# A change to a kernel

A Trainium2 kernel in Tile for eight cores. Each change is traced through the code before it is run; then its result is given, and at the end why.

## The inputs

From the reference program:

~~~python
kernel_name = 'mk_hybrid_d1_jaxref_r8_c8e238'
~~~

The reference program's inputs, by name, type and shape, before any split over the cores:

~~~text
L0_attn_a_x: bfloat16 [4, 512, 256]
L0_attn_a_W_Q: bfloat16 [16, 256, 128]
L0_attn_a_W_K: bfloat16 [16, 256, 128]
L0_attn_a_W_V: bfloat16 [16, 256, 128]
L0_attn_a_W_O: bfloat16 [16, 128, 256]
L0_attn_a_b_Q: bfloat16 [16, 128]
L0_attn_a_b_K: bfloat16 [16, 128]
L0_attn_a_b_V: bfloat16 [16, 128]
L0_attn_a_b_O: bfloat16 [256]
L0_attn_b_Wqa: bfloat16 [256, 64]
L0_attn_b_Wqb: bfloat16 [64, 3072]
L0_attn_b_Wkva: bfloat16 [256, 128]
L0_attn_b_Wkvb: bfloat16 [64, 4096]
L0_attn_b_Wout: bfloat16 [2048, 256]
L0_ffn_conv_w: bfloat16 [256, 2]
L0_ffn_Wq: bfloat16 [256, 128]
L0_ffn_Wk: bfloat16 [256, 128]
L0_ffn_Wv: bfloat16 [256, 256]
L0_ffn_Wg: bfloat16 [256, 256]
L0_ffn_router_w: bfloat16 [16, 16, 2]
L0_ffn_Wout: bfloat16 [256, 256]
~~~

## The kernel

This version passes the check below. Parts that the changes do not touch are left out, as marked.

~~~python
import contextlib
import numpy as np
import ml_dtypes
import concourse.bass as bass
from concourse import mybir
F32 = mybir.dt.float32
BF = mybir.dt.bfloat16
I32 = mybir.dt.int32
AF = mybir.ActivationFunctionType
ALU = mybir.AluOpType
AX = mybir.AxisListType
GROUP = [list(range(8))]
EPS = 1e-5
# ... lines 14 to 26 left out
def _tables():
    pos = np.arange(512, dtype=np.float64)
    th = 10000.0 ** (-2.0 * np.arange(32) / 64.0)
    ang = pos[:, None] * th[None, :]
    cos = np.repeat(np.cos(ang), 2, axis=1)
    sin = np.repeat(np.sin(ang), 2, axis=1)
    rope = np.zeros((8, 128, 2, 64), np.float32)
    for c in range(8):
        p = 8 * np.arange(64) + c
        rope[c, :64, 0] = cos[p].T
        rope[c, 64:, 0] = cos[p].T
        rope[c, :64, 1] = sin[p].T
        rope[c, 64:, 1] = sin[p].T
    mask = np.zeros((8, 128, 16), np.float32)
    for c in range(8):
        for k in range(128):
            for i in range(16):
                mask[c, k, i] = 1.0 if 8 * (k % 16) + k // 16 <= 8 * i + c else 0.0
    inv = 10000.0 ** (-np.arange(0, 8, 2) / 8.0)
    rel = np.zeros((128, 8), np.float32)
    for ch in range(128):
        f = inv[ch % 4]
        for d in range(4):
            rel[ch, d] = np.cos(d * f)
            rel[ch, 4 + d] = np.sin(d * f)
    ident = np.eye(128, dtype=np.float32)
    hs = np.zeros((128, 2, 128), np.float32)
    for q in range(128):
# ... lines 55 to 71 stand in the diff
    kp = 8 * (np.arange(128) % 16) + np.arange(128) // 16
    t_dmask = nc.inline_tensor((kp[:, None] <= kp[None, :]).astype(np.float32), name="t_dmask")
# ... lines 74 to 80 stand in the diff
        tc.sbuf_pool(name="small", bufs=4) as sp,
        tc.psum_pool(name="ps", bufs=8) as pp,
    ):
        def bank(shape, dt=F32):
            return pp.tile(shape, dt, name="bank", tag="bank")
        a_stack = contextlib.ExitStack()
        ap = a_stack.enter_context(tc.sbuf_pool(name="attn", bufs=1))
        wp = a_stack.enter_context(tc.sbuf_pool(name="attn_w", bufs=2))
        x_p = ap.tile([128, 4, 256], BF, name="x_p")
        for t in range(4):
            eng = (nc.sync, nc.scalar)[t % 2]
            eng.dma_start(out=x_p[:, t], in_=A("x")[0, 128 * t:128 * t + 128].rearrange("(i c) d -> c i d", c=8))
        idf = cp.tile([128, 128], F32, name="idf")
        idb = cp.tile([128, 128], BF, name="idb")
# ... lines 95 to 114 left out
        nc.sync.dma_start(out=bo_b[:], in_=A("b_O")[None, :].broadcast_to((128, 256)))
        nc.sync.dma_start(out=idf[:], in_=t_idf[:, :])
        fq = cp.tile([128, 2, 128], BF, name="fq")
        fk = cp.tile([128, 2, 128], BF, name="fk")
        fks = cp.tile([128, 2, 128], BF, name="fks")
        fv = cp.tile([128, 2, 256], BF, name="fv")
        fg = cp.tile([128, 2, 256], BF, name="fg")
        for w, nm in ((fq, "Wq"), (fk, "Wk"), (fv, "Wv"), (fg, "Wg")):
            nc.sync.dma_start(out=w[:], in_=Fi(nm).rearrange("(p c) e -> p c e", c=2))
        fo = cp.tile([128, 2, 256], BF, name="fo")
        nc.sync.dma_start(out=fo[:], in_=Fi("Wout").rearrange("(c p) f -> p c f", p=128))
        cwb = cp.tile([128, 2, 2], BF, name="cwb")
        nc.sync.dma_start(out=cwb[:], in_=Fi("conv_w").rearrange("(p c) k -> p c k", c=2))
        rwb = cp.tile([128, 256, 2], BF, name="rwb")
        nc.sync.dma_start(
            out=rwb[:].rearrange("p v k -> p (v k)"),
            in_=Fi("router_w").rearrange("h v k -> (h v k)")[None, :].broadcast_to((128, 512)),
# ... lines 132 to 141 stand in the diff
        nc.sync.dma_start(out=wkva[:], in_=B("Wkva").rearrange("(p c) r -> p c r", c=2))
        wqb = cp.tile([64, 16, 192], BF, name="wqb")
        nc.sync.dma_start(out=wqb[:], in_=B("Wqb").rearrange("r (h e) -> r h e", h=16))
        wkvb = cp.tile([64, 16, 256], BF, name="wkvb")
        nc.sync.dma_start(out=wkvb[:], in_=B("Wkvb").rearrange("r (h e) -> r h e", h=16))
        wob = cp.tile([128, 16, 256], BF, name="wob")
        nc.sync.dma_start(out=wob[:], in_=B("Wout").rearrange("(h e) f -> e h f", h=16))
# ... lines 149 to 160 stand in the diff
            nc.vector.tensor_scalar(ib[:], ib[:], -1.0, float(0x5F3759DF), ALU.mult, ALU.add)
            y = ib[:].bitcast(F32)
            for it in range(iters):
                o = dst if it == iters - 1 else y
                nc.vector.tensor_tensor(t[:], y, y, ALU.mult)
                nc.vector.scalar_tensor_tensor(t[:], t[:], -0.5, src, ALU.mult, ALU.mult)
                nc.vector.scalar_tensor_tensor(o, t[:], 1.5, y, ALU.add, ALU.mult)
        def layernorm(x3, xn3, P, n):
# ... lines 169 to 180 stand in the diff
        layernorm(x_p[:], xnf[:], 128, 4)
        xnh = ap.tile([128, 4, 256], BF, name="xnh")
        xnl = ap.tile([128, 4, 256], BF, name="xnl")
        xh = ap.tile([128, 2, 512], BF, name="xh")
        xl = ap.tile([128, 2, 512], BF, name="xl")
        for t in range(4):
            nc.scalar.copy(xnh[:, t], xnf[:, t])
            (nc.vector, nc.gpsimd)[t % 2].tensor_tensor(xnl[:, t], xnf[:, t], xnh[:, t], ALU.subtract)
        for src, dst, eng in ((xnh, xh, nc.scalar.copy), (xnl, xl, nc.vector.tensor_copy)):
            ps = bank([128, 2, 512], BF)
            for t in range(4):
                for c in range(2):
                    nc.tensor.transpose(ps[:, c, 128 * t:128 * t + 128], src[:, t, c::2], idb[:])
            eng(dst[:], ps[:])
        xs = (xh, xl)
        bT = cp.tile([128, 3, 8], F32, name="bT")
        psb = bank([128, 3, 8], BF)
# ... lines 198 to 206 left out
        def proj_qk(h):
            qh, ql, kh, kl = (wp.tile([128, 512], BF, name=nm) for nm in ("qh", "ql", "kh", "kl"))
            for w, n, hi, lo in ((wq, 0, qh, ql), (wk, 1, kh, kl)):
                ps = bank([128, 512])
# ... lines 211 to 218 left out
        def proj_v(g, t):
            ps = bank([128, 4, 128])
# ... lines 221 to 236 left out
        def scores(qh, ql, kh, kl):
# ... lines 238 to 240 left out
            at = 0
            for grp in spans:
                n0 = at
                ps = bank([128, 512])
# ... lines 245 to 260 left out
        def weighted(h, ph, pl):
            rc = sp.tile([128, 4], F32, name="rc")
# ... lines 263 to 281 left out
        def transp(h, znh, znl):
            pt = bank([128, 2, 4, 128], BF)
            for n, z in enumerate((znh, znl)):
                for q in range(4):
                    nc.tensor.transpose(pt[:, n, q], z[:, q], idb[:])
            nc.scalar.copy(zh[:, h], pt[:, 0])
            nc.vector.tensor_copy(zl[:, h], pt[:, 1])
        xr = ap.tile([128, 4, 256], F32, name="xr")
        bo2 = ap.tile([128, 256], F32, name="bo2")
        def bias_rows():
            ps = bank([128, 256])
            for h in range(8):
                nc.tensor.matmul(ps[:], lhsT=bvT[:, h:h + 1].broadcast_to((128, 128)), rhs=wo[:, h], start=(h == 0), stop=(h == 7))
            nc.vector.scalar_tensor_tensor(bo2[:], bo_b[:], 0.5, ps[:], ALU.mult, ALU.add)
            for t in range(4):
                nc.vector.scalar_tensor_tensor(xr[:, t], x_p[:, t], 0.5, bo2[:], ALU.mult, ALU.add)
        po = [None] * 4
        def outproj(heads):
            for q in range(4):
                if po[q] is None:
                    po[q] = bank([128, 256])
# ... lines 303 to 308 stand in the diff
            if it < 8:
                P[it] = scores(*qk.pop(it))
            if it < 7:
                qk[it + 1] = proj_qk(it + 1)
            if it == 0:
                for t in range(4):
                    proj_v(0, t)
            elif it < 5:
# ... lines 317 to 322 stand in the diff
                outproj(range(7))
            if it >= 2:
                transp(it - 2, *Z.pop(it - 2))
        outproj([7])
        snd = ap.tile([128, 4, 256], F32, name="snd", tag="xnf")
        for q in range(4):
            nc.vector.tensor_tensor(snd[:, q], po[q][:], xr[:, q], ALU.add)
        rcv = cp.tile([64, 8, 256], F32, name="rcv")
        with tc.collective(replica_groups=GROUP, shared_outs=[rcv[:]], sems=1) as cc:
# ... lines 332 to 377 stand in the diff
            ps = bank([128, 8, 64], BF)
            for h in range(8):
                nc.tensor.transpose(ps[:, h], wqb[:, 8 * g + h, 0:128], idb[:64, :64])
            nc.any.tensor_copy(wqT[:, 8 * g:8 * g + 8], ps[:])
        for g in range(4):
            ps = bank([128, 4, 2, 64], BF)
            for h in range(4):
                for s in range(2):
                    nc.tensor.transpose(ps[:, h, s], wkvb[:, 4 * g + h, 128 * s:128 * s + 128], idb[:64, :64])
            nc.any.tensor_copy(wkT[:, 4 * g:4 * g + 4], ps[:])
        wqn = cp.tile([64, 8, 2, 64], BF, name="wqn")
        for g in range(2):
            ps = bank([64, 8, 64])
            for h in range(8):
                nc.tensor.matmul(ps[:, h], lhsT=wqT[:, 8 * g + h], rhs=wkT[:, 8 * g + h, 0], start=True, stop=True)
            nc.any.tensor_copy(wqn[:, 4 * g:4 * g + 4].rearrange("p a b c -> p (a b) c"), ps[:])
        vo = cp.tile([128, 8, 256], BF, name="vo")
        for g in range(4):
            ps = bank([128, 2, 256])
            for m in range(2):
                for par in range(2):
                    h = 2 * (2 * g + m) + par
                    nc.tensor.matmul(ps[64 * par:64 * par + 64, m], lhsT=wkT[:, h, 1], rhs=wob[:, h], start=True, stop=True)
            nc.any.tensor_copy(vo[:, 2 * g:2 * g + 2], ps[:])
        wqp = cp.tile([64, 8, 2, 64], BF, name="wqp")
        wqs = cp.tile([64, 8, 2, 64], BF, name="wqs")
        wq4 = wqb[:].rearrange("p (a b) e -> p a b e", b=2)
        for par in range(2):
            src = wq4[:, :, par, 128:192]
            s2 = src.rearrange("p a (j two) -> p a j two", two=2)
            d2 = wqs[:, :, 1 - par].rearrange("p a (j two) -> p a j two", two=2)
            nc.gpsimd.tensor_copy(wqp[:, :, 1 - par], src)
            nc.gpsimd.tensor_scalar(d2[:, :, :, 0], s2[:, :, :, 1], -1.0, None, ALU.mult)
            nc.gpsimd.tensor_copy(d2[:, :, :, 1], s2[:, :, :, 0])
        wks = cp.tile([128, 2, 64], BF, name="wks")
        s2 = wkva[:, :, 64:128].rearrange("p c (j two) -> p c j two", two=2)
# ... lines 414 to 445 stand in the diff
            proj(pqk[:, 1], lambda c: fk[:, c])
# ... lines 447 to 573 stand in the diff
        pk2 = bank([128, 256])
        pq = bank([64, 256])
        for c in range(2):
# ... lines 577 to 581 left out
        kown = cp.tile([128, 4, 64], BF, name="kown")
        nc.scalar.copy(kown[0:64], pk[0:64].rearrange("p (t i) -> p t i", t=4))
        kt1 = wp.tile([128, 4, 64], F32, name="kt1")
# ... lines 585 to 591 stand in the diff
        k1 = cp.tile([128, 8, 4, 64], BF, name="k1")
        with tc.collective(replica_groups=GROUP, shared_outs=[k1[:]], sems=1) as cc:
            (sem,) = cc.sems
            inc = cc.remote_dma_broadcast_einops(k1[:], kown[:], remote_sem=sem, repeat="R p t i -> S p R t i")
# ... lines 596 to 672 stand in the diff
~~~

## The check

Each version is built for the chip and then run in the instruction-level simulator with its race detector on. The run must end, and the outputs must be finite and agree with the reference within bounds. A version can fail by a data race, a semaphore race, a deadlock, NaN or inf, wrong values, a read of memory that it has not written, or a refusal by the build. The simulator fills memory that was never written with NaN and refuses most reads of bytes that still belong to an earlier tile. Tile gives a tile its slot at its first write; tiles of one tag take their slots in the order in which the code first writes them, while other ready work may be reordered; a deadlock over slots is found when the kernel is built. The race detector takes semaphore waits and drains, with what follows from them, as order. Queue order serves between TensorE's matmuls and transposes, except in the row-tile case below; on another engine it does not order a compute instruction's write after an earlier compute instruction's read, whatever the distance. It also counts as data races, when nothing orders them, two engines on one PSUM bank and 32-partition quadrant, reads included; two matmuls from different row tiles of one tiling mode into one bank and quadrant; and two Pool instructions in which different Q7 cores both read or both write the same 16 partitions, the cores being counted from each operand's start partition. A wait on an engine's compute instruction covers its earlier compute instructions. Most reads of SBUF or PSUM bytes last written under another tensor's name are refused, padding included.

## Change 1, to the kernel above

~~~diff
--- before.py
+++ after.py
@@ -55,17 +55,25 @@
         for v in range(256):
             if q // 8 == v // 16:
                 hs[q, v // 128, v % 128] = 1.0
-    st = np.zeros((128, 2, 16), np.float32)
+    st = np.zeros((128, 2, 4, 64), np.float32)
+    eb = np.zeros((64, 4, 2, 128), np.float32)
     for v in range(256):
-        st[v % 128, v // 128, v // 16] = 1.0 / 16.0
-    return rope, mask, rel, ident, hs, st
+        for t in range(4):
+            st[v % 128, v // 128, t, 16 * t + v // 16] = 1.0 / 16.0
+            eb[16 * t + v // 16, t, v // 128, v % 128] = 1.0
+    lc = np.zeros((64, 65), np.float32)
+    for p in range(64):
+        for m in range(64):
+            lc[p, m] = 1.0 if p % 16 == m % 16 and p // 16 <= m // 16 else 0.0
+        lc[p, 64] = (p // 16 + 1) / 2.0
+    return rope, mask, rel, ident, hs, st, eb, lc
 def kernel(tc, ins, outs):
     nc = tc.nc
     A = lambda n: ins["L0_attn_a_" + n]
     B = lambda n: ins["L0_attn_b_" + n]
     Fi = lambda n: ins["L0_ffn_" + n]
     out = outs[0]
-    rope_np, mask_np, rel_np, ident_np, hs_np, st_np = _tables()
+    rope_np, mask_np, rel_np, ident_np, hs_np, st_np, eb_np, lc_np = _tables()
     bf = lambda a: a.astype(ml_dtypes.bfloat16)
     t_rope = nc.inline_tensor(rope_np, name="t_rope")
     t_mask = nc.inline_tensor(bf(mask_np), name="t_mask")
@@ -74,7 +82,9 @@
     t_rel = nc.inline_tensor(rel_np, name="t_rel")
     t_idf = nc.inline_tensor(ident_np, name="t_idf")
     t_idb = nc.inline_tensor(bf(ident_np), name="t_idb")
-    t_hs = nc.inline_tensor(bf(hs_np), name="t_hs")
+    t_hs = nc.inline_tensor(hs_np, name="t_hs")
+    t_eb = nc.inline_tensor(eb_np, name="t_eb")
+    t_lc = nc.inline_tensor(lc_np, name="t_lc")
     t_st = nc.inline_tensor(st_np, name="t_st")
     with (
         tc.sbuf_pool(name="const", bufs=1) as cp,
@@ -132,10 +142,14 @@
         )
         rel = cp.tile([128, 8], F32, name="rel")
         nc.sync.dma_start(out=rel[:], in_=t_rel[:, :])
-        hs = cp.tile([128, 2, 128], BF, name="hs")
+        hs = cp.tile([128, 2, 128], F32, name="hs")
         nc.sync.dma_start(out=hs[:], in_=t_hs[:, :, :])
-        st = cp.tile([128, 2, 16], F32, name="st")
-        nc.sync.dma_start(out=st[:], in_=t_st[:, :, :])
+        st = cp.tile([128, 2, 4, 64], F32, name="st")
+        nc.sync.dma_start(out=st[:], in_=t_st[:, :, :, :])
+        eb = cp.tile([64, 4, 2, 128], F32, name="eb")
+        nc.sync.dma_start(out=eb[:], in_=t_eb[:, :, :, :])
+        lc = cp.tile([64, 65], F32, name="lc")
+        nc.sync.dma_start(out=lc[:], in_=t_lc[:, :])
         wqa = cp.tile([128, 2, 64], BF, name="wqa")
         nc.sync.dma_start(out=wqa[:], in_=B("Wqa").rearrange("(p c) r -> p c r", c=2))
         wkva = cp.tile([128, 2, 128], BF, name="wkva")
@@ -149,12 +163,14 @@
         pid = nc.sync.partition_id()
         rope = cp.tile([128, 2, 64], F32, name="rope")
         nc.sync.dma_start(out=rope[:], in_=t_rope[bass.ds(pid, 1)].rearrange("o p k i -> (o p) k i"))
+        cosb = cp.tile([128, 64], BF, name="cosb")
+        nc.gpsimd.tensor_copy(cosb[:], rope[:, 0])
         mask = cp.tile([128, 16], BF, name="mask")
         nc.sync.dma_start(out=mask[:], in_=t_mask[bass.ds(pid, 1)].rearrange("o p i -> (o p) i"))
         warm = cp.tile([1, 1], F32, name="warm")
         nc.gpsimd.memset(warm[:], 0.0)
         nc.scalar.activation(warm[:], warm[:], AF.Exp)
-        def rsqrt(dst, src, shape, iters=3):
+        def rsqrt(dst, src, shape, iters=2):
             ib = sp.tile(shape, I32, name="rs_i", tag="rs_i%d" % shape[1])
             t = sp.tile(shape, F32, name="rs_t", tag="rs_t%d" % shape[1])
             nc.vector.tensor_scalar(ib[:], src.bitcast(I32), 1, None, ALU.logical_shift_right)
@@ -169,12 +185,11 @@
             s6 = sp.tile([P, n, 6], F32, name="s6", tag="s6")
             mv = sp.tile([P, n, 2], F32, name="mv", tag="mv")
             rs = sp.tile([P, n], F32, name="rs", tag="rs")
-            ve = sp.tile([P, n], F32, name="ve", tag="ve")
             for t in range(n):
                 nc.vector.bn_stats(s6[:, t], x3[:, t])
                 nc.vector.bn_aggr(mv[:, t], s6[:, t])
-            nc.vector.tensor_scalar(ve[:], mv[:, :, 1], EPS, None, ALU.add)
-            rsqrt(rs[:], ve[:], [P, n])
+                if t % 2:
+                    nc.gpsimd.tensor_scalar(rs[:, t - 1:t + 1], mv[:, t - 1:t + 1, 1], EPS, -0.5, ALU.add, ALU.pow)
             for t in range(n):
                 nc.vector.tensor_scalar(xn3[:, t], x3[:, t], mv[:, t, 0:1], rs[:, t:t + 1], ALU.subtract, ALU.mult)
         xnf = ap.tile([128, 4, 256], F32, name="xnf", tag="xnf")
@@ -303,6 +318,50 @@
                 for h in heads:
                     for zz in (zh, zl):
                         nc.tensor.matmul(po[q][:], lhsT=zz[:, h, q], rhs=wo[:, h], start=(h == 0 and zz is zh), stop=(h == 7 and zz is zl))
+        cw = cp.tile([128, 2, 2], F32, name="cw")
+        rd = cp.tile([128, 256], F32, name="rd")
+        wr = cp.tile([128, 2, 16], F32, name="wr")
+        wvc = cp.tile([128, 2, 256], F32, name="wvc")
+        vm = cp.tile([128, 2, 16], F32, name="vm")
+        wvh = cp.tile([128, 2, 256], BF, name="wvh")
+        wvl = cp.tile([128, 2, 256], BF, name="wvl")
+        wrh = cp.tile([128, 2, 16, 8], BF, name="wrh")
+        wrl = cp.tile([128, 2, 16, 8], BF, name="wrl")
+        wth = cp.tile([128, 2, 4, 64], BF, name="wth")
+        wtl = cp.tile([128, 2, 4, 64], BF, name="wtl")
+        fof = cp.tile([128, 2, 256], F32, name="fof")
+        lcb = cp.tile([64, 64], BF, name="lcb")
+        nc.gpsimd.memset(wth[:], 0.0)
+        nc.gpsimd.memset(wtl[:], 0.0)
+        def ffn_prep():
+            ks_src = fk[:].rearrange("p c (h two f) -> p c h two f", two=2, f=4)
+            ks_dst = fks[:].rearrange("p c (h two f) -> p c h two f", two=2, f=4)
+            for c in range(2):
+                nc.gpsimd.tensor_copy(ks_dst[:, c, :, 0], ks_src[:, c, :, 1])
+                nc.gpsimd.tensor_scalar(ks_dst[:, c, :, 1], ks_src[:, c, :, 0], -1.0, None, ALU.mult)
+            nc.vector.tensor_copy(cw[:], cwb[:])
+            nc.vector.tensor_copy(lcb[:], lc[:, 0:64])
+            nc.scalar.copy(fof[:], fo[:])
+            nc.vector.tensor_tensor(rd[:], rwb[:, :, 0], rwb[:, :, 1], ALU.subtract)
+            for c in range(2):
+                tmp = wvc[:, c]
+                nc.vector.tensor_tensor(tmp, fv[:, c], rd[:], ALU.mult)
+                nc.vector.tensor_reduce(wr[:, c], tmp.rearrange("p (h v) -> p h v", v=16), AX.X, ALU.add)
+                nc.vector.tensor_reduce(vm[:, c], fv[:, c].rearrange("p (h v) -> p h v", v=16), AX.X, ALU.add)
+                nc.vector.scalar_tensor_tensor(
+                    wvc[:, c].rearrange("p (h v) -> p h v", v=16),
+                    vm[:, c].unsqueeze(2).broadcast_to((128, 16, 16)), -1.0 / 16.0,
+                    fv[:, c].rearrange("p (h v) -> p h v", v=16), ALU.mult, ALU.add,
+                )
+            nc.vector.tensor_copy(wvh[:], wvc[:])
+            nc.gpsimd.tensor_tensor(wvl[:], wvc[:], wvh[:], ALU.subtract)
+            for c in range(2):
+                wb = wr[:, c].unsqueeze(2).broadcast_to((128, 16, 8))
+                nc.vector.tensor_copy(wrh[:, c], wb)
+                nc.vector.tensor_tensor(wrl[:, c], wb, wrh[:, c], ALU.subtract)
+                for t in range(4):
+                    nc.vector.tensor_copy(wth[:, c, t, 16 * t:16 * t + 16], wrh[:, c, :, 0])
+                    nc.vector.tensor_copy(wtl[:, c, t, 16 * t:16 * t + 16], wrl[:, c, :, 0])
         qk = {0: proj_qk(0)}
         P, Z = {}, {}
         for it in range(10):
@@ -317,6 +376,7 @@
                 proj_v(1, it - 1)
             elif it == 5:
                 bias_rows()
+                ffn_prep()
             if 1 <= it < 9:
                 Z[it - 1] = weighted(it - 1, *P.pop(it - 1))
             if it == 9:
@@ -332,46 +392,17 @@
             (sem,) = cc.sems
             inc = cc.remote_dma_broadcast_einops(rcv[:], snd[:], remote_sem=sem, rearrange="R (S p) q f -> S (q p) R f")
             cc.wait_inc(sem, inc, acquire=[rcv[:]])
-        x1 = cp.tile([64, 4, 256], F32, name="x1")
-        rv = rcv[:].rearrange("p (t k) f -> p t k f", k=2)
-        nc.vector.tensor_tensor(x1[:], rv[:, :, 0], rv[:, :, 1], ALU.add)
+        x1 = cp.tile([128, 2, 256], F32, name="x1")
+        rv = rcv[:].rearrange("p (a b k) f -> p a b k f", a=2, b=2)
+        nc.vector.tensor_tensor(x1[0:64, 0], rv[:, 0, 0, 0], rv[:, 0, 0, 1], ALU.add)
+        nc.vector.tensor_tensor(x1[64:128, 0], rv[:, 0, 1, 0], rv[:, 0, 1, 1], ALU.add)
+        nc.gpsimd.tensor_tensor(x1[64:128, 1], rv[:, 1, 1, 0], rv[:, 1, 1, 1], ALU.add)
+        nc.vector.tensor_tensor(x1[0:64, 1], rv[:, 1, 0, 0], rv[:, 1, 0, 1], ALU.add)
         a_stack.close()
         b_stack = contextlib.ExitStack()
         bp = b_stack.enter_context(tc.sbuf_pool(name="late", bufs=1))
         fp = b_stack.enter_context(tc.sbuf_pool(name="ffn_w", bufs=1))
         wp = b_stack.enter_context(tc.sbuf_pool(name="late_w", bufs=2))
-        ks_src = fk[:].rearrange("p c (h two f) -> p c h two f", two=2, f=4)
-        ks_dst = fks[:].rearrange("p c (h two f) -> p c h two f", two=2, f=4)
-        for c in range(2):
-            nc.gpsimd.tensor_copy(ks_dst[:, c, :, 0], ks_src[:, c, :, 1])
-            nc.gpsimd.tensor_scalar(ks_dst[:, c, :, 1], ks_src[:, c, :, 0], -1.0, None, ALU.mult)
-        cw = cp.tile([128, 2, 2], F32, name="cw")
-        nc.vector.tensor_copy(cw[:], cwb[:])
-        rd = cp.tile([128, 256], F32, name="rd")
-        nc.vector.tensor_tensor(rd[:], rwb[:, :, 0], rwb[:, :, 1], ALU.subtract)
-        wr = cp.tile([128, 2, 16], F32, name="wr")
-        wvc = cp.tile([128, 2, 256], F32, name="wvc")
-        vm = cp.tile([128, 2, 16], F32, name="vm")
-        for c in range(2):
-            tmp = wp.tile([128, 256], F32, name="wtmp")
-            nc.vector.tensor_tensor(tmp[:], fv[:, c], rd[:], ALU.mult)
-            nc.vector.tensor_reduce(wr[:, c], tmp[:].rearrange("p (h v) -> p h v", v=16), AX.X, ALU.add)
-            nc.vector.tensor_reduce(vm[:, c], fv[:, c].rearrange("p (h v) -> p h v", v=16), AX.X, ALU.add)
-            nc.vector.scalar_tensor_tensor(
-                wvc[:, c].rearrange("p (h v) -> p h v", v=16),
-                vm[:, c].unsqueeze(2).broadcast_to((128, 16, 16)), -1.0 / 16.0,
-                fv[:, c].rearrange("p (h v) -> p h v", v=16), ALU.mult, ALU.add,
-            )
-        wvh = cp.tile([128, 2, 256], BF, name="wvh")
-        wvl = cp.tile([128, 2, 256], BF, name="wvl")
-        nc.vector.tensor_copy(wvh[:], wvc[:])
-        nc.vector.tensor_tensor(wvl[:], wvc[:], wvh[:], ALU.subtract)
-        wrh = cp.tile([128, 2, 16, 8], BF, name="wrh")
-        wrl = cp.tile([128, 2, 16, 8], BF, name="wrl")
-        for c in range(2):
-            wb = wr[:, c].unsqueeze(2).broadcast_to((128, 16, 8))
-            nc.vector.tensor_copy(wrh[:, c], wb)
-            nc.vector.tensor_tensor(wrl[:, c], wb, wrh[:, c], ALU.subtract)
         wqT = cp.tile([128, 16, 64], BF, name="wqT")
         wkT = cp.tile([128, 16, 2, 64], BF, name="wkT")
         for g in range(2):
@@ -414,32 +445,30 @@
         d2 = wks[:].rearrange("p c (j two) -> p c j two", two=2)
         nc.gpsimd.tensor_scalar(d2[:, :, :, 0], s2[:, :, :, 1], -1.0, None, ALU.mult)
         nc.gpsimd.tensor_copy(d2[:, :, :, 1], s2[:, :, :, 0])
-        def ffn(xin, n):
-            xn = fp.tile([64, 4, 256], F32, name="f_xn")
-            layernorm(xin[:], xn[:], 64, 4)
-            pt = bank([128, 2, 4, 64])
-            for c in range(2):
-                for t in range(4):
-                    nc.tensor.transpose(pt[:, c, t], xn[:, t, c::2], idf[:64, :64])
-            a = fp.tile([128, 2, 4, 64], F32, name="f_a")
-            for c in range(2):
-                nc.scalar.activation(a[:, c], pt[:, c], AF.Identity, scale=cw[:, c, 1:2])
-                nc.vector.scalar_tensor_tensor(a[:, c, 1:4], pt[:, c, 0:3], cw[:, c, 0:1], a[:, c, 1:4], ALU.mult, ALU.add)
+        def ffn(xin, xout, last):
+            xn = fp.tile([128, 2, 256], F32, name="f_xn")
+            layernorm(xin[:], xn[:], 128, 2)
+            a = fp.tile([128, 2, 256], F32, name="f_a")
             u = fp.tile([128, 2, 256], F32, name="f_u")
-            av = a[:].rearrange("p c t i -> p c (t i)")
-            nc.scalar.activation(u[:], av, AF.Tanh, scale=0.5)
             hf = fp.tile([128, 2, 256], F32, name="f_hf")
-            nc.vector.scalar_tensor_tensor(hf[:], u[:], 1.0, av, ALU.add, ALU.mult)
             hh = fp.tile([128, 2, 256], BF, name="f_hh")
             hl = fp.tile([128, 2, 256], BF, name="f_hl")
-            nc.scalar.copy(hh[:], hf[:])
-            nc.vector.tensor_tensor(hl[:], hf[:], hh[:], ALU.subtract)
-            def proj(dst, w_hi, w_lo=None):
-                prods = [(w_hi, hh), (w_hi, hl)] + ([(w_lo, hh)] if w_lo is not None else [])
-                k, last = 0, 2 * len(prods) - 1
+            for c in range(2):
+                pt = bank([128, 256])
+                for t in range(2):
+                    nc.tensor.transpose(pt[:, 128 * t:128 * t + 128], xn[:, t, c::2], idf[:])
+                nc.scalar.activation(a[:, c], pt[:], AF.Identity, scale=cw[:, c, 1:2])
+                nc.vector.scalar_tensor_tensor(a[:, c, 64:256], pt[:, 0:192], cw[:, c, 0:1], a[:, c, 64:256], ALU.mult, ALU.add)
+                nc.scalar.activation(u[:, c], a[:, c], AF.Tanh, scale=0.5)
+                nc.vector.scalar_tensor_tensor(hf[:, c], u[:, c], 1.0, a[:, c], ALU.add, ALU.mult)
+                nc.scalar.copy(hh[:, c], hf[:, c])
+                nc.vector.tensor_tensor(hl[:, c], hf[:, c], hh[:, c], ALU.subtract)
+            def proj(dst, w_hi, w_lo=None, lo=True):
+                prods = [(w_hi, hh)] + ([(w_hi, hl)] if lo else []) + ([(w_lo, hh)] if w_lo is not None else [])
+                k, end = 0, 2 * len(prods) - 1
                 for c in range(2):
                     for w, x in prods:
-                        nc.tensor.matmul(dst, lhsT=w(c), rhs=x[:, c], start=(k == 0), stop=(k == last))
+                        nc.tensor.matmul(dst, lhsT=w(c), rhs=x[:, c], start=(k == 0), stop=(k == end))
                         k += 1
             pqk = bank([128, 2, 256])
             proj(pqk[:, 0], lambda c: fq[:, c])
@@ -447,127 +476,112 @@
             pks = bank([128, 2, 256])
             proj(pks[:, 0], lambda c: fks[:, c])
             proj(pks[:, 1], lambda c: wrh[:, c].rearrange("p h r -> p (h r)"), lambda c: wrl[:, c].rearrange("p h r -> p (h r)"))
+            pd = bank([64, 2, 64])
+            k = 0
+            for t in range(4):
+                for c in range(2):
+                    for w, x in ((wth, hh), (wth, hl), (wtl, hh)):
+                        nc.tensor.matmul(pd[:, 0], lhsT=w[:, c, t], rhs=x[:, c, 64 * t:64 * t + 64], start=(k == 0), stop=(k == 23))
+                        k += 1
             pv = bank([128, 2, 256])
             for m in range(2):
                 proj(pv[:, m], lambda c: wvh[:, c, 128 * m:128 * m + 128], lambda c: wvl[:, c, 128 * m:128 * m + 128])
             pg = bank([128, 2, 256])
             for m in range(2):
-                proj(pg[:, m], lambda c: fg[:, c, 128 * m:128 * m + 128])
-            pd = bank([64, 4, 16])
-            for t in range(4):
-                k = 0
-                for c in range(2):
-                    for x, w in ((hh, wrh), (hl, wrh), (hh, wrl)):
-                        nc.tensor.matmul(pd[:, t], lhsT=x[:, c, 64 * t:64 * t + 64], rhs=w[:, c, :, 0], start=(k == 0), stop=(k == 5))
-                        k += 1
+                proj(pg[:, m], lambda c: fg[:, c, 128 * m:128 * m + 128], lo=not last)
             uq = fp.tile([128, 256], F32, name="f_uq")
             q4 = fp.tile([128, 256], F32, name="f_q4")
             nc.scalar.activation(uq[:], pqk[:, 0], AF.Tanh, scale=0.25)
             nc.vector.scalar_tensor_tensor(q4[:], uq[:], 1.0, pqk[:, 0], ALU.add, ALU.mult)
+            off = (0, 256, 448, 576)
+            pr = fp.tile([128, 640], F32, name="f_pr")
+            pa = [bank([128, 448]), bank([128, 448])]
+            pb = bank([128, 2, 192])
+            nc.vector.tensor_tensor(pr[:, 0:256], q4[:], pqk[:, 1], ALU.mult)
+            for c in range(2):
+                nc.tensor.matmul(pa[c][:, 0:256], lhsT=hs[:, c], rhs=pr[:, 0:256], start=True, stop=True)
             sg = fp.tile([128, 256], BF, name="f_sg")
             nc.vector.tensor_scalar(sg[:], pks[:, 1], 0.0, -0.5, ALU.is_ge, ALU.add)
-            off = (0, 256, 448, 576)
-            pr = fp.tile([128, 640], F32, name="f_pr")
-            nc.vector.tensor_tensor(pr[:, 0:256], q4[:], pqk[:, 1], ALU.mult)
+            kds, sss = [], []
             for d in (1, 2, 3):
                 w = 64 * (4 - d)
-                kd = wp.tile([128, 192], F32, name="f_kd")
-                ss = wp.tile([128, 192], BF, name="f_ss")
-                nc.scalar.activation(kd[:, :w], pqk[:, 1, 0:w], AF.Identity, scale=rel[:, d:d + 1])
-                nc.vector.scalar_tensor_tensor(kd[:, :w], pks[:, 0, 0:w], rel[:, 4 + d:5 + d], kd[:, :w], ALU.mult, ALU.add)
-                nc.gpsimd.tensor_tensor(ss[:, :w], sg[:, 0:w], sg[:, 64 * d:256], ALU.mult)
-                nc.vector.scalar_tensor_tensor(kd[:, :w], ss[:, :w], 0.0, kd[:, :w], ALU.is_gt, ALU.mult)
-                nc.vector.tensor_tensor(pr[:, off[d]:off[d] + w], q4[:, 64 * d:256], kd[:, :w], ALU.mult)
-            prh = fp.tile([128, 640], BF, name="f_prh")
-            prl = fp.tile([128, 640], BF, name="f_prl")
-            nc.scalar.copy(prh[:], pr[:])
-            nc.vector.tensor_tensor(prl[:], pr[:], prh[:], ALU.subtract)
+                kd = fp.tile([128, w], F32, name="f_kd%d" % d)
+                ss = fp.tile([128, w], BF, name="f_ss%d" % d)
+                nc.scalar.activation(kd[:], pqk[:, 1, 0:w], AF.Identity, scale=rel[:, d:d + 1])
+                nc.gpsimd.tensor_tensor(ss[:], sg[:, 0:w], sg[:, 64 * d:256], ALU.mult)
+                kds.append(kd)
+                sss.append(ss)
+            for d in (1, 2, 3):
+                w = 64 * (4 - d)
+                kd, ss = kds[d - 1], sss[d - 1]
+                nc.vector.scalar_tensor_tensor(kd[:], pks[:, 0, 0:w], rel[:, 4 + d:5 + d], kd[:], ALU.mult, ALU.add)
+                nc.vector.scalar_tensor_tensor(kd[:], ss[:], 0.0, kd[:], ALU.is_gt, ALU.mult)
+                nc.vector.tensor_tensor(pr[:, off[d]:off[d] + w], q4[:, 64 * d:256], kd[:], ALU.mult)
+                for c in range(2):
+                    if d == 1:
+                        nc.tensor.matmul(pa[c][:, 256:448], lhsT=hs[:, c], rhs=pr[:, 256:448], start=True, stop=True)
+                    if d == 3:
+                        nc.tensor.matmul(pb[:, c], lhsT=hs[:, c], rhs=pr[:, 448:640], start=True, stop=True)
             vs = fp.tile([128, 2, 256], F32, name="f_vs")
             nc.scalar.copy(vs[:], pv[:])
+            ob = fp.tile([128, 2, 256], F32, name="f_ob")
+            tm = fp.tile([128, 2, 384], F32, name="f_tm")
+            for c in range(2):
+                nc.vector.tensor_tensor(ob[:, c], pa[c][:, 0:256], vs[:, c], ALU.mult)
+            for c in range(2):
+                nc.vector.tensor_tensor(tm[:, c, 0:192], pa[c][:, 256:448], vs[:, c, 0:192], ALU.mult)
+            nc.vector.tensor_tensor(ob[:, :, 64:256], ob[:, :, 64:256], tm[:, :, 0:192], ALU.add)
+            nc.vector.tensor_tensor(tm[:, :, 192:320], pb[:, :, 0:128], vs[:, :, 0:128], ALU.mult)
+            nc.vector.tensor_tensor(tm[:, :, 320:384], pb[:, :, 128:192], vs[:, :, 0:64], ALU.mult)
+            nc.vector.tensor_tensor(ob[:, :, 128:256], ob[:, :, 128:256], tm[:, :, 192:320], ALU.add)
+            nc.vector.tensor_tensor(ob[:, :, 192:256], ob[:, :, 192:256], tm[:, :, 320:384], ALU.add)
+            sq = fp.tile([128, 2, 256], F32, name="f_sq")
+            for c in range(2):
+                nc.scalar.activation(sq[:, c], ob[:, c], AF.Square)
+            rows = [sp.tile([64, 64], F32, name="f_w%d" % n) for n in range(4)]
+            ab, s2, cnt, w0 = rows
+            sb = sp.tile([64, 64], BF, name="f_sb")
+            nc.vector.tensor_scalar(sb[:], pd[:, 0], 0.0, -0.5, ALU.is_ge, ALU.add)
+            nc.tensor.matmul(pd[:, 1], lhsT=lcb[:], rhs=sb[:], start=True, stop=True)
+            nc.scalar.activation(ab[:], pd[:, 0], AF.Abs)
+            nc.scalar.activation(ab[:], ab[:], AF.Exp, scale=-0.5)
+            nc.vector.tensor_scalar(s2[:], ab[:], 1.0, None, ALU.add)
+            nc.vector.scalar_tensor_tensor(cnt[:], pd[:, 1], 2.0, sb[:], ALU.mult, ALU.mult)
+            nc.vector.scalar_tensor_tensor(cnt[:], cnt[:], lc[:, 64:65], s2[:], ALU.add, ALU.mult)
+            nc.vector.scalar_tensor_tensor(w0[:], cnt[:], 2048.0 * EPS, cnt[:], ALU.mult, ALU.mult)
             ug = fp.tile([128, 2, 256], F32, name="f_ug")
             nc.scalar.activation(ug[:], pg[:], AF.Tanh, scale=0.25)
             nc.vector.scalar_tensor_tensor(ug[:], ug[:], 1.0, pg[:], ALU.add, ALU.mult)
-            dt_ = sp.tile([64, 4, 16], F32, name="f_dt")
-            nc.vector.tensor_copy(dt_[:], pd[:])
-            s2t = sp.tile([64, 4, 16], F32, name="f_s2t")
-            nc.vector.tensor_scalar(s2t[:], dt_[:], 0.0, -0.5, ALU.is_ge, ALU.add)
-            cnt = sp.tile([64, 4, 16], F32, name="f_cnt")
-            nc.vector.memset(cnt[:], 1.0)
-            for d in (1, 2, 3):
-                e = sp.tile([64, 3, 16], F32, name="f_e")
-                nc.vector.tensor_tensor(e[:, :4 - d], s2t[:, 0:4 - d], s2t[:, d:4], ALU.mult)
-                nc.vector.scalar_tensor_tensor(cnt[:, d:4], e[:, :4 - d], 0.0, cnt[:, d:4], ALU.is_gt, ALU.add)
-            ab = sp.tile([64, 4, 16], F32, name="f_ab")
-            nc.scalar.activation(ab[:], dt_[:], AF.Abs)
-            nc.scalar.activation(ab[:], ab[:], AF.Exp, scale=-0.5)
-            nc.vector.scalar_tensor_tensor(cnt[:], ab[:], 1.0, cnt[:], ALU.add, ALU.mult)
-            w0 = sp.tile([64, 4, 16], F32, name="f_w0")
-            nc.vector.scalar_tensor_tensor(w0[:], cnt[:], 2048.0 * EPS, cnt[:], ALU.mult, ALU.mult)
-            ob = fp.tile([128, 2, 256], F32, name="f_ob")
-            tm = fp.tile([128, 2, 384], F32, name="f_tm")
-            for c in range(2):
-                pa = bank([128, 448])
-                pb = bank([128, 192])
-                for k, p in enumerate((prh, prl)):
-                    nc.tensor.matmul(pa[:], lhsT=hs[:, c], rhs=p[:, 0:448], start=(k == 0), stop=(k == 1))
-                for k, p in enumerate((prh, prl)):
-                    nc.tensor.matmul(pb[:], lhsT=hs[:, c], rhs=p[:, 448:640], start=(k == 0), stop=(k == 1))
-                nc.vector.tensor_tensor(ob[:, c], pa[:, 0:256], vs[:, c], ALU.mult)
-                nc.vector.tensor_tensor(tm[:, c, 0:192], pa[:, 256:448], vs[:, c, 0:192], ALU.mult)
-                nc.vector.tensor_tensor(tm[:, c, 192:320], pb[:, 0:128], vs[:, c, 0:128], ALU.mult)
-                nc.vector.tensor_tensor(tm[:, c, 320:384], pb[:, 128:192], vs[:, c, 0:64], ALU.mult)
-            nc.vector.tensor_tensor(ob[:, :, 64:256], ob[:, :, 64:256], tm[:, :, 0:192], ALU.add)
-            nc.vector.tensor_tensor(ob[:, :, 128:256], ob[:, :, 128:256], tm[:, :, 192:320], ALU.add)
-            nc.vector.tensor_tensor(ob[:, :, 192:256], ob[:, :, 192:256], tm[:, :, 320:384], ALU.add)
-            sq = fp.tile([128, 2, 256], F32, name="f_sq")
-            nc.scalar.activation(sq[:], ob[:], AF.Square)
-            nc.gpsimd.tensor_tensor(ob[:], ob[:], ug[:], ALU.mult)
-            pw = bank([64, 4, 16])
-            for t in range(4):
+            og = fp.tile([128, 2, 256], F32, name="f_og")
+            nc.gpsimd.tensor_tensor(og[:], ob[:], ug[:], ALU.mult)
+            pw = bank([64, 64])
+            for c in range(2):
+                for t in range(4):
+                    nc.tensor.matmul(pw[:], lhsT=st[:, c, t], rhs=sq[:, c, 64 * t:64 * t + 64], start=(c == 0 and t == 0), stop=(c == 1 and t == 3))
+            wv_ = sp.tile([64, 64], F32, name="f_wv")
+            nc.vector.tensor_tensor(wv_[:], pw[:], w0[:], ALU.add)
+            rs = sp.tile([64, 64], F32, name="f_rs")
+            rsqrt(rs[:], wv_[:], [64, 64])
+            pbc = bank([128, 2, 256])
+            yf = fp.tile([128, 2, 256], BF if last else F32, name="f_yf%d" % last)
+            for c in range(2):
+                for t in range(4):
+                    nc.tensor.matmul(pbc[:, c, 64 * t:64 * t + 64], lhsT=eb[:, t, c], rhs=rs[:], start=True, stop=True)
+                nc.vector.tensor_tensor(yf[:, c], og[:, c], pbc[:, c], ALU.mult)
+            wout = fo if last else fof
+            for t in range(2):
+                po = bank([128, 256])
                 for c in range(2):
-                    nc.tensor.matmul(pw[:, t], lhsT=sq[:, c, 64 * t:64 * t + 64], rhs=st[:, c], start=(c == 0), stop=(c == 1))
-            wv_ = sp.tile([64, 64], F32, name="f_wv")
-            nc.vector.tensor_tensor(wv_[:], pw[:].rearrange("p t h -> p (t h)"), w0[:].rearrange("p t h -> p (t h)"), ALU.add)
-            rs = sp.tile([64, 64], F32, name="f_rs")
-            rsqrt(rs[:], wv_[:], [64, 64], 3)
-            rx = fp.tile([64, 4, 16, 16], F32, name="f_rx")
-            nc.vector.tensor_copy(rx[:], rs[:].rearrange("p (t h) -> p t h", t=4).unsqueeze(3).broadcast_to((64, 4, 16, 16)))
-            pb = bank([128, 2, 256])
-            for c in range(2):
-                for t in range(4):
-                    nc.tensor.matmul(
-                        pb[:, c, 64 * t:64 * t + 64], lhsT=rx[:, t, 8 * c:8 * c + 8].rearrange("p h r -> p (h r)"),
-                        rhs=idf[:64, :64], start=True, stop=True,
-                    )
-            yf = fp.tile([128, 2, 256], F32, name="f_yf")
-            nc.vector.tensor_tensor(yf[:], ob[:], pb[:], ALU.mult)
-            yh = fp.tile([128, 2, 256], BF, name="f_yh")
-            yl = fp.tile([128, 2, 256], BF, name="f_yl")
-            nc.scalar.copy(yh[:], yf[:])
-            nc.vector.tensor_tensor(yl[:], yf[:], yh[:], ALU.subtract)
-            res = []
-            for tt in range(2):
-                po = bank([64, 2, 256])
-                for t2 in range(2):
-                    t = 2 * tt + t2
-                    k = 0
-                    for c in range(2):
-                        for y in (yh, yl):
-                            nc.tensor.matmul(po[:, t2], lhsT=y[:, c, 64 * t:64 * t + 64], rhs=fo[:, c], start=(k == 0), stop=(k == 3))
-                            k += 1
-                res.append(po)
-            return res
-        def add_ffn(xo, xi, res):
-            for tt in range(2):
-                nc.vector.scalar_tensor_tensor(xo[:, 2 * tt:2 * tt + 2], res[tt][:], 0.25, xi[:, 2 * tt:2 * tt + 2], ALU.mult, ALU.add)
-        x2 = cp.tile([64, 4, 256], F32, name="x2")
-        add_ffn(x2, x1, ffn(x1, 1))
-        xn = wp.tile([64, 4, 256], BF, name="b_xn")
-        layernorm(x2[:], xn[:], 64, 4)
-        pt = bank([128, 2, 4, 64], BF)
-        for c in range(2):
-            for t in range(4):
-                nc.tensor.transpose(pt[:, c, t], xn[:, t, c::2], idb[:64, :64])
+                    nc.tensor.matmul(po[:], lhsT=yf[:, c, 128 * t:128 * t + 128], rhs=wout[:, c], start=(c == 0), stop=(c == 1))
+                nc.vector.scalar_tensor_tensor(xout[:, t], po[:], 0.25, xin[:, t], ALU.mult, ALU.add)
+        x2 = cp.tile([128, 2, 256], F32, name="x2")
+        ffn(x1, x2, 0)
+        xn = wp.tile([128, 2, 256], BF, name="b_xn")
+        layernorm(x2[:], xn[:], 128, 2)
+        pt = bank([128, 2, 2, 128], BF)
+        for t in range(2):
+            for c in range(2):
+                nc.tensor.transpose(pt[:, c, t], xn[:, t, c::2], idb[:])
         xT = bp.tile([128, 2, 256], BF, name="b_xT")
         nc.vector.tensor_copy(xT[:], pt[:].rearrange("p c t i -> p c (t i)"))
         pk = bank([128, 256])
@@ -585,7 +599,6 @@
         kt2 = wp.tile([128, 4, 64], F32, name="kt2")
         rb = lambda s, k, n: rope[s, k].unsqueeze(1).broadcast_to((s.stop - s.start, n, 64))
         hi64 = slice(64, 128)
-        all_ = slice(0, 128)
         nc.vector.tensor_tensor(kt1[hi64], pk[hi64].rearrange("p (t i) -> p t i", t=4), rb(hi64, 0, 4), ALU.mult)
         nc.vector.tensor_tensor(kt2[hi64], pk2[hi64].rearrange("p (t i) -> p t i", t=4), rb(hi64, 1, 4), ALU.mult)
         nc.vector.tensor_tensor(kown[hi64], kt1[hi64], kt2[hi64], ALU.add)
@@ -596,77 +609,108 @@
             cc.wait_inc(sem, inc, acquire=[k1[:]])
         qa = bp.tile([64, 256], BF, name="qa")
         nc.scalar.copy(qa[:], pq[:])
-        qE = bp.tile([128, 4, 4, 8, 16], BF, name="qE")
-        qO = bp.tile([128, 4, 4, 8, 16], BF, name="qO")
-        for a in range(8):
-            pn = bank([128, 256])
-            ppe = bank([128, 2, 256])
-            nc.tensor.matmul(pn[:], lhsT=wqn[:, a].rearrange("p b c -> p (b c)"), rhs=qa[:], start=True, stop=True)
-            nc.tensor.matmul(ppe[:, 0], lhsT=wqp[:, a].rearrange("p b c -> p (b c)"), rhs=qa[:], start=True, stop=True)
-            nc.tensor.matmul(ppe[:, 1], lhsT=wqs[:, a].rearrange("p b c -> p (b c)"), rhs=qa[:], start=True, stop=True)
-            pnv = pn[:].rearrange("p (t j i) -> p t j i", t=4, j=4)
-            nc.scalar.copy(qE[0:64, :, :, a], pnv[0:64])
-            nc.scalar.copy(qO[64:128, :, :, a], pnv[64:128])
-            t1 = wp.tile([128, 4, 64], BF, name="q_t1")
-            t2 = wp.tile([128, 4, 64], BF, name="q_t2")
-            nc.vector.tensor_tensor(t1[:], ppe[:, 0].rearrange("p (t i) -> p t i", t=4), rb(all_, 0, 4), ALU.mult)
-            nc.vector.tensor_tensor(t2[:], ppe[:, 1].rearrange("p (t i) -> p t i", t=4), rb(all_, 1, 4), ALU.mult)
-            t1v = t1[:].rearrange("p t (j i) -> p t j i", i=16)
-            t2v = t2[:].rearrange("p t (j i) -> p t j i", i=16)
-            nc.gpsimd.tensor_tensor(qO[0:64, :, :, a], t1v[0:64], t2v[0:64], ALU.add)
-            nc.gpsimd.tensor_tensor(qE[64:128, :, :, a], t1v[64:128], t2v[64:128], ALU.add)
+        qE = bp.tile([128, 16, 8, 16], BF, name="qE")
+        qO = bp.tile([128, 16, 8, 16], BF, name="qO")
+        for g in range(4):
+            pn = bank([128, 2, 256])
+            pp1 = bank([128, 2, 256])
+            pp2 = bank([128, 2, 256])
+            for m in range(2):
+                a = 2 * g + m
+                for dst, w in ((pp1, wqp), (pp2, wqs), (pn, wqn)):
+                    nc.tensor.matmul(dst[:, m], lhsT=w[:, a].rearrange("p b c -> p (b c)"), rhs=qa[:], start=True, stop=True)
+            def perm(ap):
+                return ap.rearrange("p m (b i) -> p b m i", i=16)
+            aa = slice(2 * g, 2 * g + 2)
+            t0 = wp.tile([128, 8, 64], BF, name="q_t0")
+            t1 = wp.tile([128, 8, 64], BF, name="q_t1")
+            t2 = wp.tile([128, 8, 64], BF, name="q_t2")
+            nc.scalar.copy(t0[:], pp1[:].rearrange("p m (t i) -> p (m t) i", i=64))
+            nc.vector.tensor_tensor(t2[:], pp2[:].rearrange("p m (t i) -> p (m t) i", i=64), rb(slice(0, 128), 1, 8), ALU.mult)
+            nc.vector.tensor_tensor(t1[:], t0[:], cosb[:].unsqueeze(1).broadcast_to((128, 8, 64)), ALU.mult)
+            t1v = perm(t1[:].rearrange("p (m t) i -> p m (t i)", m=2))
+            t2v = perm(t2[:].rearrange("p (m t) i -> p m (t i)", m=2))
+            nc.vector.tensor_tensor(qO[0:64, :, aa], t1v[0:64], t2v[0:64], ALU.add)
+            nc.gpsimd.tensor_tensor(qE[64:128, :, aa], t1v[64:128], t2v[64:128], ALU.add)
+            pnv = perm(pn[:])
+            nc.scalar.copy(qE[0:64, :, aa], pnv[0:64])
+            nc.scalar.copy(qO[64:128, :, aa], pnv[64:128])
         kE = bp.tile([128, 4, 4, 8, 16], BF, name="kE")
         kO = bp.tile([128, 4, 4, 8, 16], BF, name="kO")
-        for b in range(4):
-            kv = k1[:, :, b].rearrange("p c (j i) -> p j c i", i=16)
-            nc.vector.tensor_copy(kE[:, b], kv)
-            nc.vector.tensor_copy(kO[64:128, b], kv[0:64])
-            nc.gpsimd.tensor_copy(kO[0:64, b], kv[64:128])
         ca = bp.tile([128, 4, 4, 65], BF, name="ca")
         nc.gpsimd.memset(ca[:, :, :, 64:65], 1.0)
         oT = bp.tile([128, 8, 4, 64], BF, name="oT")
         SB = 1.0 / float(np.sqrt(192.0))
-        x3 = bp.tile([64, 4, 256], F32, name="x3")
-        for b in range(4):
+        x3 = cp.tile([128, 2, 256], F32, name="x3")
+        first = (0, 4, 8, 7)
+        on = {}
+        def b_keys(b):
+            kv = k1[:, :, b].rearrange("p c (j i) -> p j c i", i=16)
+            nc.vector.tensor_copy(kE[:, b], kv)
+            nc.vector.tensor_copy(kO[64:128, b], kv[0:64])
+            nc.vector.tensor_copy(kO[0:64, b], kv[64:128])
             pc = bank([128, 4, 64], BF)
             for j in range(4):
                 nc.tensor.transpose(pc[:, j], kE[0:64, b, j].rearrange("p c i -> p (c i)"), idb[:64, :64])
             nc.vector.tensor_copy(ca[:, b, :, 0:64], pc[:])
-            on = [None, None]
-            for par in range(2):
-                kk, qq = ((kE, qE), (kO, qO))[par]
-                P = {}
-                for j in range(4):
-                    ps = bank([128, 4 - j, 8, 16])
-                    nc.tensor.matmul(ps[:], lhsT=kk[:, b, j].rearrange("p c i -> p (c i)"), rhs=qq[:, b, j:4], start=True, stop=True)
-                    P[j] = wp.tile([128, 4 - j, 8, 16], BF, name="P%d" % j)
-                    nc.scalar.activation(P[j][:], ps[:], AF.Exp, scale=SB)
-                    nc.vector.tensor_tensor(P[j][:, 0], P[j][:, 0], mask[:].unsqueeze(1).broadcast_to((128, 8, 16)), ALU.mult)
-                po = bank([128, 4, 65])
-                for jq in range(4):
-                    for j in range(jq + 1):
-                        nc.tensor.matmul(po[:, jq], lhsT=P[j][:, jq - j].rearrange("p a i -> p (a i)"), rhs=ca[:, b, j], start=(j == 0), stop=(j == jq))
-                rc = sp.tile([128, 4], F32, name="b_rc")
-                nc.vector.reciprocal(rc[:], po[:, :, 64])
-                on[par] = wp.tile([128, 4, 64], BF, name="on%d" % par)
-                nc.vector.tensor_tensor(on[par][:], po[:, :, 0:64], rc[:].unsqueeze(2).broadcast_to((128, 4, 64)), ALU.mult)
+        def b_scores(b, par):
+            kk, qq = ((kE, qE), (kO, qO))[par]
+            P = wp.tile([128, 10, 8, 16], BF, name="P")
+            for at, js in ((0, (0,)), (4, (1, 3)), (8, (2,))):
+                ps = bank([128, 4, 8, 16])
+                n = 0
+                for j in js:
+                    nc.tensor.matmul(
+                        ps[:, n:n + 4 - j], lhsT=kk[:, b, j].rearrange("p c i -> p (c i)"),
+                        rhs=qq[:, 4 * b + j:4 * b + 4], start=True, stop=True,
+                    )
+                    n += 4 - j
+                nc.scalar.activation(P[:, at:at + n], ps[:, 0:n], AF.Exp, scale=SB)
+                for j in js:
+                    eng = nc.gpsimd if j in (0, 3) else nc.vector
+                    eng.tensor_tensor(P[:, first[j]], P[:, first[j]], mask[:].unsqueeze(1).broadcast_to((128, 8, 16)), ALU.mult)
+            return P
+        def b_weighted(b, par, P):
+            po = bank([128, 4, 65])
+            for jq in range(4):
+                for n, j in enumerate(range(jq, -1, -1)):
+                    nc.tensor.matmul(po[:, jq], lhsT=P[:, first[j] + jq - j].rearrange("p a i -> p (a i)"), rhs=ca[:, b, j], start=(n == 0), stop=(n == jq))
+            rc = sp.tile([128, 4], F32, name="b_rc")
+            nc.vector.reciprocal(rc[:], po[:, :, 64])
+            on[b, par] = wp.tile([128, 4, 64], BF, name="on%d" % par)
+            nc.vector.tensor_tensor(on[b, par][:], po[:, :, 0:64], rc[:].unsqueeze(2).broadcast_to((128, 4, 64)), ALU.mult)
+        def b_transp(b):
             pto = bank([128, 4, 8, 16], BF)
             for par in range(2):
                 for jq in range(4):
-                    nc.tensor.transpose(pto[64 * par:64 * par + 64, jq].rearrange("p h i -> p (h i)"), on[par][:, jq], idb[:])
+                    nc.tensor.transpose(pto[64 * par:64 * par + 64, jq].rearrange("p h i -> p (h i)"), on[b, par][:, jq], idb[:])
             nc.vector.tensor_copy(oT[:, :, b].rearrange("p h (j i) -> p j h i", i=16), pto[:])
-            pf_ = bank([64, 256])
+        def b_out(t):
+            pf_ = bank([128, 256])
             for a in range(8):
-                nc.tensor.matmul(pf_[:], lhsT=oT[:, a, b], rhs=vo[:, a], start=(a == 0), stop=(a == 7))
-            nc.vector.tensor_tensor(x3[:, b], pf_[:], x2[:, b], ALU.add)
-        x4 = bp.tile([64, 4, 256], BF, name="x4")
-        add_ffn(x4, x3, ffn(x3, 2))
-        fin = cp.tile([64, 8, 4, 256], BF, name="fin")
+                nc.tensor.matmul(pf_[:], lhsT=oT[:, a, 2 * t:2 * t + 2].rearrange("p b i -> p (b i)"), rhs=vo[:, a], start=(a == 0), stop=(a == 7))
+            nc.vector.tensor_tensor(x3[:, t], pf_[:], x2[:, t], ALU.add)
+        Ps = {}
+        for n in range(11):
+            if n < 8:
+                if n % 2 == 0:
+                    b_keys(n // 2)
+                Ps[n] = b_scores(n // 2, n % 2)
+            if 1 <= n <= 8:
+                b_weighted((n - 1) // 2, (n - 1) % 2, Ps.pop(n - 1))
+            if n >= 3 and n % 2:
+                b_transp((n - 3) // 2)
+            if n in (6, 10):
+                b_out((n - 6) // 4)
+        x4 = bp.tile([128, 2, 256], BF, name="x4")
+        ffn(x3, x4, 1)
+        fin = cp.tile([128, 8, 2, 256], BF, name="fin")
         with tc.collective(replica_groups=GROUP, shared_outs=[fin[:]], sems=1) as cc:
             (sem,) = cc.sems
             inc = cc.remote_dma_broadcast_einops(fin[:], x4[:], remote_sem=sem, repeat="R p t f -> S p R t f")
             cc.wait_inc(sem, inc, acquire=[fin[:]])
         for t in range(4):
             eng = (nc.sync, nc.scalar)[t % 2]
-            eng.dma_start(out=out[t].rearrange("(i c) f -> i c f", c=8), in_=fin[:, :, t])
+            h = t % 2
+            eng.dma_start(out=out[t].rearrange("(i c) f -> i c f", c=8), in_=fin[64 * h:64 * h + 64, :, t // 2])
         b_stack.close()
~~~

### Trace

1. The hunks in order.
- Tables: `st` becomes [128,2,4,64]; `eb` [64,4,2,128] and `lc` [64,65] are new; `hs` becomes F32.
- `cosb` is a Pool copy of rope's cosine. `rsqrt` takes 2 iterations. `layernorm` gets a Pool add/pow in place of `ve`.
- `ffn_prep` hoists the weight work into the attention loop and adds `wth`, `wtl`, `fof`, `lcb`.
- `x1` becomes [128,2,256], filled by three DVE adds and one Pool add.
- `ffn` is rewritten on 128 partitions with banks pt, pqk, pks, pd, pv, pg, pa×2, pb, pw, pbc, po.
- The q projections go in four groups. The b attention is pipelined over `P` and `on`. `x3`, `x4` and `fin` are reshaped.

2. Layout of `x1`. `rv` splits the eight rows as (a b k), so token block t = 2a+b. Block 0 goes to x1[0:64,0], block 1 to x1[64:128,0], block 3 to x1[64:128,1], block 2 to x1[0:64,1]. All four quarters are written. Both inputs of each add start at partition 0, so the mixed-quadrant hang in the Trainium skill's VectorE page does not arise. Transposing x[:,t] puts columns at 128a+64b+i = 64t+i, which the shift `pt[:, 0:192]` into `a[:, c, 64:256]` needs.

3. Does the Pool add, reading from partition 0 and writing from 64, conflict with other Pool work? Its counted cores 0-3 read 0-63 and write 64-127. A full-height instruction such as the write of `wks` uses core 4 for 64-79. The bytes differ, and `x1` feeds DVE `bn_stats`, which the following Pool `pow` must wait for. The old code had the same kind of neighbours (the `qE[64:128]` add and the full-height `ca` memset). No shared bytes are seen; how the detector treats disjoint bytes in one partition group remains a small risk.

4. `layernorm`: at t=1 Pool writes rs[:,0:2] from mv[:,0:2,1], and at t=3 it writes rs[:,2:4]. For n=2 only t=1 fires and covers both. Every operand is in SBUF, which Pool can reach. (var+EPS)^-0.5 is the right quantity. The Trainium skill does not say whether Pool takes `pow`; nothing printed forbids it.

5. `rsqrt` with iters=2: iteration 0 writes `y`, iteration 1 writes `dst`. Two Newton steps leave about 5e-6, well below bf16 rounding. The remaining call in `ffn` uses [64,64], with tags rs_i64 and rs_t64.

6. `ffn_prep`: `tmp = wvc[:, c]` is written with fv·rd and reduced to `wr`, then the stt overwrites it from `vm` and `fv`, not from itself. Are `wth` and `wtl` fully written? The Pool memsets cover all of them, then DVE fills columns 16t..16t+15; for t=3 that is 48..63. The overlap is a tracked write after write. `fks`, `cw` and `fof` are all written before `ffn`. These names live in `cp`, so closing `a_stack` does not touch them.

7. `pd[:,0]`: 4·2·3 = 24 matmuls, start at k=0, stop at 23, all on the same 64 columns. Zero weight columns add zero to the rows of other t, so row 16t+h ends with block t's head h. Then `pd[:,1]` gets a start=True matmul in the same bank. Does that spoil `pd[:,0]`? The Trainium skill's PSUM page says the first flag clears written bits, not data, and nobody accumulates onto `pd[:,0]` any more. `sb` is read from `pd[:,0]` before that matmul by data dependence. The later ACT read of `pd[:,0]` and DVE read of `pd[:,1]` are a same-bank pair of one tile, and such pairs are serialized by the bank tracker.

8. Count: `sb` is ±0.5, and `pd[:,1]` sums sb over earlier and own blocks. 2·pd1·sb gives ±0.5 per block; adding (t+1)/2 gives the number of equal signs. For t=0: 0.5+0.5 = 1. For t=3 with all equal: 2+2 = 4. This equals the old loop's result. The stt takes one PSUM operand only.

9. Products: pr[:,0:256], then 256:448, 448:576, 576:640. `pa[c]` takes 448 F32 = 1792 B, within a bank; `pb` takes 2·192·4 = 1536 B. Matmul operands here are F32 with F32 (`hs`, `pr`; `st`, `sq`; `eb`, `rs`; `yf`, `fof`), or BF with BF for `yf` and `fo` in the last call. `pb` columns 0:128 and 128:192 match d=2 and d=3.

10. Slots of the eight banks: pt twice are released after their reads. Then pqk, pks, pd, pv, pg, pa0, pa1, pb make eight. `pw` is the ninth; it needs one released, and pqk ends with the `kd` activations and `pr`, which do not depend on `pw`. pbc and the two po follow with pks and pv free. No cycle appears. In `pbc`, PE writes for c=1 follow a DVE read for c=0, again tracked on the bank.

11. q projections: per g three banks of 2·256 F32, full 2 KiB each. `perm` splits 256 into 16 groups of 16, index 4t+j, and `qq[:, 4 * b + j:4 * b + 4]` uses that index. g=0 writes a=0,1 and g=3 writes 6,7; both partition halves of qE and qO are written. `cosb` rounds to bf16 where `t1` was already bf16, so the added error is of a size already present.

12. b scores: group j=0 fills P 0..3; (1,3) fills 4..6 and 7; j=2 fills 8..9. `first=(0,4,8,7)` agrees. Exp reads 0:n with n = 4, 4, 2, all written. Pool masks slots 0 and 7 in SBUF, DVE masks 4 and 8: disjoint slices. `P` has two buffers: scores n=2 needs weighted(0), which was issued at n=1. `on0` for b=1 is written at n=3 before transp(0), on the second buffer. transp runs at n=3,5,7,9 for b=0..3; `b_out` at 6 needs b 0,1 and at 10 needs 2,3. All are present.

13. Final: `fin` [128,8,2,256] is filled by the broadcast, and output t reads partitions 64(t%2) onward with index t//2, matching step 2. Space: `st` +1920, `eb` 4096, `lc` 260, `hs` +512, `cosb` 128, new prep tiles about 4.2 KB, `x3` 2048, against −8192 for `fin` and −4096 for `x1` and `x2`. Growth is small.

14. Weighing: no index, slot or bank fault survives. The riskiest new access is the cross-half Pool add into `x1[64:128, 1]`. Behind it come Pool `pow` and the dropped low parts in the last FFN. The version is expected to pass.

Verdict before the run: it passes the check (chance of passing: 70 in 100).

### Result

The version was refused by the build.

~~~text
AssertionError: tensor_scalar on nc.gpsimd: op0=add and op1=pow must each be one of bypass, add, subtract, mult, max, min, is_equal, is_gt, is_ge, is_le, is_lt, the Pool engine's TENSOR_SCALAR op set (neuron-cc: NCC_IXCG966 "Instruction engine check failed (Pool)"; a bit-vector op pair is a Vector-engine-only form there, NCC_IBIR766). not_equal and the bit-vector ops run on nc.vector.tensor_scalar; divide, pow, mod and abs_max on neither engine's tensor_scalar
~~~

## Trying a fix

The build refuses a `tensor_scalar` on `nc.gpsimd` with op0=add and op1=pow. The only printed call with that pair is the new one in `layernorm`, which raises `mv[:, t - 1:t + 1, 1]` plus `EPS` to -0.5. Pool's listed set has add but no pow, and the message excludes pow from the Vector engine's `tensor_scalar` too, so changing the engine alone cures nothing. The repair has to form the inverse square root otherwise. The Pool call keeps its legal add, per pair, into a restored `ve`, and the existing `rsqrt` finishes. It is given three iterations there, as `layernorm` had before, because the default of two was introduced together with `pow`. The other printed Pool `tensor_scalar` calls use mult alone, which is in the list.

~~~diff
--- before.py
+++ after.py
@@ -186,9 +186,11 @@
             mv = sp.tile([P, n, 2], F32, name="mv", tag="mv")
             rs = sp.tile([P, n], F32, name="rs", tag="rs")
+            ve = sp.tile([P, n], F32, name="ve", tag="ve")
             for t in range(n):
                 nc.vector.bn_stats(s6[:, t], x3[:, t])
                 nc.vector.bn_aggr(mv[:, t], s6[:, t])
                 if t % 2:
-                    nc.gpsimd.tensor_scalar(rs[:, t - 1:t + 1], mv[:, t - 1:t + 1, 1], EPS, -0.5, ALU.add, ALU.pow)
+                    nc.gpsimd.tensor_scalar(ve[:, t - 1:t + 1], mv[:, t - 1:t + 1, 1], EPS, None, ALU.add)
+            rsqrt(rs[:], ve[:], [P, n], 3)
             for t in range(n):
                 nc.vector.tensor_scalar(xn3[:, t], x3[:, t], mv[:, t, 0:1], rs[:, t:t + 1], ALU.subtract, ALU.mult)
~~~

No pow remains, every column of `ve` is written for n of 2 and 4, and `rsqrt` covers the whole tile. The added tiles take a few bytes per partition. The refusal came at the first `layernorm`, so everything later is untested by the build. The main risk is the Pool add into `x1[64:128, 1]`: its cores 0 to 3 write partitions that cores 4 to 7 write in full-height Pool instructions such as those for `wks`, perhaps unordered. Chance of passing: 57 in 100.

The patched version passed the check.

The run confirms that the refusal is gone and that the cross-half add into `x1[64:128, 1]`, unchanged, passes the check; the patched version was not run on a chip. The patch cures the fault. It gives up the power on Pool, whose work returns to `rsqrt` on the Vector engine. "a few bytes per partition" is too low: `ve` and the `rs_i` and `rs_t` tags for widths 2 and 4, four slots each, need at least 256.

## Why change 1 failed

Step 4 let the line pass because nothing printed forbade it. The rule that decides comes from the build's own assertion: each of the two ops of a `tensor_scalar` on `nc.gpsimd` is tested on its own against the Pool engine's set, so a legal add does not carry an illegal second op. Before the change, `layernorm` was protected by taking only the `EPS` add in a `tensor_scalar` and leaving the root to `rsqrt`, whose shift, multiplies and adds use no power op.

On a chip. The build refuses this version, so no program exists and nothing reaches a chip.

The trace in hindsight. Step 4 went wrong. It stood on the failing line, checked the slices, the memory and the formula, and then closed with "nothing printed forbids it". That is the absence of a rule used as a licence. The printed change gave a warning: the passing kernel had no `ALU.pow` in its printed lines and reached the same value by an add on the Vector engine followed by the integer-seeded `rsqrt`, while the new line asked for both an unusual op and a different engine. The exact op set was not printed before the run, but the doubt was enough to rank this line as the likeliest failure.

Step 14 ranked the cross-half Pool add into `x1[64:128, 1]` as riskier and put `pow` behind it. That add stayed unchanged in the patched version, which passed.

Step 13 says the growth is small but omits the four new F32 tiles of [64, 64] (`f_w0` to `f_w3`, in place of the old [64, 4, 16] tiles) and other new work tiles such as `f_og` and `f_kd1` to `f_kd3`. The patched version did not contradict its conclusion.

To carry over. When a change puts an ALU op into an instruction form or onto an engine where the passing kernel never uses it, find a rule that admits that op in that form; `pow` as a `tensor_scalar` op is refused on Pool and on the Vector engine alike.
